# A change to a kernel

A Trainium2 kernel in raw Bass. Each change is traced through the code before it is run; then its result is given, and at the end why.

## The inputs

From the reference program:

~~~python
kernel_name = 'mk_decoder_postln_d1_seqx_r8_16c136'
~~~

The reference program's inputs, by name, type and shape:

~~~text
x: float32 [16, 128, 128]
ctx_1024: float32 [16, 128, 128]
mask_BxS2_bk0: bool [16, 128]
L0_attn_W_in: float32 [128, 384]
L0_attn_b_in: float32 [384]
L0_attn_short_w: float32 [384, 3]
L0_attn_short_b: float32 [384]
L0_attn_inner_w: float32 [128, 4]
L0_attn_inner_b: float32 [128]
L0_attn_W_out: float32 [128, 128]
L0_attn_b_out: float32 [128]
L0_xattn_sa_wq: float32 [128, 1024]
L0_xattn_sa_wk: float32 [128, 1024]
L0_xattn_sa_wv: float32 [128, 1024]
L0_xattn_sa_wo: float32 [1024, 128]
L0_xattn_sa_bo: float32 [128]
L0_xattn_ca_wq: float32 [128, 1024]
L0_xattn_ca_wk: float32 [128, 1024]
L0_xattn_ca_wv: float32 [128, 1024]
L0_xattn_ca_wo: float32 [1024, 128]
L0_xattn_ca_bo: float32 [128]
L0_xattn_ln1_g: float32 [128]
L0_xattn_ln1_b: float32 [128]
L0_xattn_ln2_g: float32 [128]
L0_xattn_ln2_b: float32 [128]
L0_xattn_ln3_g: float32 [128]
L0_xattn_ln3_b: float32 [128]
L0_xattn_fc1_w: float32 [128, 512]
L0_xattn_fc1_b: float32 [512]
L0_xattn_fc2_w: float32 [512, 128]
L0_xattn_fc2_b: float32 [128]
L0_ffn_g_e: float32 [16, 128]
L0_ffn_b_e: float32 [16, 128]
L0_ffn_W1_e: float32 [16, 128, 128]
L0_ffn_b1_e: float32 [16, 128]
L0_ffn_W2_e: float32 [16, 128, 128]
L0_ffn_b2_e: float32 [16, 128]
L0_ffn_g_s: float32 [128]
L0_ffn_b_s: float32 [128]
L0_ffn_W1_s: float32 [128, 128]
L0_ffn_b1_s: float32 [128]
L0_ffn_W2_s: float32 [128, 128]
L0_ffn_b2_s: float32 [128]
~~~

## The kernel

This version passes the check below. Parts that the changes do not touch are left out, as marked.

~~~python
from contextlib import ExitStack
from itertools import count
import numpy as np
import concourse.bass as bass
from concourse import mybir
F32 = mybir.dt.float32
F32R = mybir.dt.float32r
BF16 = mybir.dt.bfloat16
U8 = mybir.dt.uint8
ALU = mybir.AluOpType
ACT = mybir.ActivationFunctionType
NSEQ, L, D = 16, 128, 128
H, DH = 16, 64
# ... lines 14 to 19 stand in the diff
T = NSEQ * L
PAIR = 2
NPAIR = NSEQ // PAIR
PCOLS = PAIR * L
HQ = 4
QUADS = PAIR * H // HQ
UNITS = H // 2
# ... lines 27 to 33 stand in the diff
HIDDEN_AHEAD = 2
FF_LOADS = 14
def wait(engine, sem, value):
    if value > 0:
        engine.wait_ge(sem, value)
def f32(ap):
    return ap.bitcast(F32)
class Split:
    def __init__(self, hi, lo):
        self.hi, self.lo = hi, lo
def mm_split(nc, out, w, wsel, x, xsel, first=True):
    nc.tensor.matmul(out, w.hi[wsel], x.hi[xsel], start=first, stop=False)
    nc.tensor.matmul(out, w.hi[wsel], x.lo[xsel], start=False, stop=False)
    return nc.tensor.matmul(out, w.lo[wsel], x.hi[xsel], start=False, stop=True)
class Kernel:
    def __init__(self, nc, io):
        self.nc, self.io = nc, io
    def sb(self, ctx, name, shape, dt=F32):
        return ctx.enter_context(self.nc.sbuf_tensor(name, shape, dt))
    def split(self, ctx, name, shape):
        return Split(self.sb(ctx, name + "_hi", shape, F32R), self.sb(ctx, name + "_lo", shape, F32R))
    def banks(self, ctx, tag):
        return [ctx.enter_context(self.nc.psum_tensor(f"{tag}_bank{i}", [128, 512], F32)) for i in range(8)]
    def sems(self, ctx, tag, names):
        return [ctx.enter_context(self.nc.semaphore(f"{tag}_{n}")) for n in names.split()]
def allocate(k, ctx):
    sb, split = k.sb, k.split
    k.ident = sb(ctx, "ident", [128, 128])
    k.half_neg = sb(ctx, "half_neg", [128, NSEQ])
    k.rows = {n: sb(ctx, "row_" + n, [128, 128]) for n in
              "sa_bo ca_bo ln1_g ln1_b ln2_g ln2_b fc2_b".split()}
    k.x1 = sb(ctx, "x1", [128, NSEQ, 128])
    k.xres = sb(ctx, "xres", [128, NSEQ, 128])
    k.x1T = split(ctx, "x1T", [128, T])
# ... lines 68 to 78 stand in the diff
def allocate_feed_forward(k, ctx):
    sb = k.sb
    k.fc1 = k.split(ctx, "fc1", [128, FF])
    k.fc1_b = sb(ctx, "fc1_b", [128, FF // 128])
    k.fc2 = sb(ctx, "fc2", [128, FF // 128, 128])
# ... lines 84 to 90 left out
    k.ff_ld, k.ff_hi, k.ff_lo = k.sems(ctx, "ffw", "ld hi lo")
def load_feed_forward(k, sp, fc1_raw, w1_raw):
    nc, io = k.nc, k.io
# ... lines 94 to 106 left out
    return engine.dma_start(dst, src_row.partition_broadcast(dst.shape[0]))
def setup_and_mixer(k):
    nc, io = k.nc, k.io
    with ExitStack() as ctx:
        xT = Split(*(part[:].rearrange("p (b l) -> p b l", b=NSEQ) for part in (k.x2T.hi, k.x2T.lo)))
# ... lines 112 to 124 stand in the diff
        b_in = k.sb(ctx, "b_in", [128, 3])
        bias = k.sb(ctx, "conv_bias", [128, 3])
        early = k.sb(ctx, "early", [128, 3, 2])
        tap_b = k.sb(ctx, "tap_b", [128, 3, 3])
# ... lines 129 to 132 left out
        C = k.sb(ctx, "C", [128, 2, 3, GRP, L])
# ... lines 134 to 136 left out
        R = k.sb(ctx, "R", [128, GRP, 128])
        N1 = k.sb(ctx, "N1", [128, GRP, 128])
        stats = k.sb(ctx, "stats", [128, NSEQ, 6])
        mv = k.sb(ctx, "mv", [128, NSEQ, 2])
# ... lines 141 to 166 stand in the diff
            return slice(g * GCOLS, (g + 1) * GCOLS)
        def ticks(stages):
            for tick in range(NGRP + 2):
                for stage, behind in stages:
                    if 0 <= tick - behind < NGRP:
                        stage(tick - behind)
        @block.sync
        def _(sp):
            sp.dma_start(w_in[:], io["W_in"]).then_inc(ld_win, 16)
            for c in range(3):
                part = np.s_[:, c * D:(c + 1) * D]
                row_broadcast(nc, sp, tap_rows[:, :, c * D:(c + 1) * D], io["short_wT"][part]).then_inc(ld_taps[c], 16)
                if c == 0:
                    sp.dma_start(xT_raw[:, seqs(0), :], io["xT"][:, seqs(0), :]).then_inc(ld_x0, 16)
            sp.dma_start(taps[:], io["short_w"].rearrange("(c p) j -> p c j", p=128)).then_inc(ld_small, 16)
            sp.dma_start(short_b[:], io["short_bT"]).then_inc(ld_small, 16)
            sp.dma_start(b_in[:], io["b_inT"]).then_inc(ld_small, 16)
            sp.dma_start(inner[:], io["inner_w"]).then_inc(ld_small, 16)
            sp.dma_start(inner_b[:], io["inner_b"].rearrange("(p o) -> p o", o=1)).then_inc(ld_small, 16)
            sp.dma_start(xT_raw[:, GRP:, :], io["xT"][:, GRP:, :]).then_inc(ld_x, 16)
            row_broadcast(nc, sp, b_out[:], io["b_out"]).then_inc(ld_tok, 16)
            sp.dma_start(w_out[:], io["W_out"]).then_inc(ld_tok, 16)
            sp.dma_start(k.xres[:], io["x"].rearrange("b p d -> p b d")).then_inc(ld_tok, 16)
# ... lines 190 to 208 stand in the diff
                nc.scalar.activation(xT.hi[:, seqs(g), 2:], xT_raw[:, seqs(g), :], ACT.Copy).then_inc(xhi, 1)
            act.wait_ge(zeros_ok, 1)
            nc.scalar.activation(xT.hi[:, :, 0:2], zeros[:], ACT.Copy).then_inc(pads_ok, 1)
            nc.scalar.activation(xT.lo[:, :, 0:2], zeros[:], ACT.Copy).then_inc(pads_ok, 1)
            for c in range(3):
                act.wait_ge(w3_ok, c + 1)
                part = np.s_[:, :, c * D:(c + 1) * D]
                nc.scalar.activation(w3.hi[part], w3_raw[part], ACT.Copy).then_inc(whi, 1)
                if c == 0:
                    x_high(0)
            act.wait_ge(bias_ok, 1)
            def next_x_high(g):
                if g + 1 < NGRP:
                    x_high(g + 1)
            def projected(g):
                for c in range(3):
                    act.wait_ge(c_mm, 3 * g + c + 1)
                    wait(act, y_ok, g - 1)
                    nc.scalar.activation(C[:, g % 2, c], bank(C_BANKS[c]), ACT.Identity,
                                         bias=bias[:, c:c + 1]).then_inc(c_ok, 1)
            def normal(g):
                act.wait_ge(shift_ok, g + 1)
                wait(act, xT_mm, g)
                wait(act, res_ok, 2 * g)
                for b in range(GRP):
                    s = g * GRP + b
                    last = nc.scalar.activation(N1[:, b], R[:, b], ACT.Identity, bias=shift[:, s:s + 1],
                                                scale=rstd[:, s:s + 1])
                last.then_inc(n_ok, 1)
# ... lines 238 to 259 stand in the diff
            nc.gpsimd.memset(k.ident[:], 0.0).then_inc(ident0, 1)
            pool.wait_ge(ident0, 1)
            nc.gpsimd.affine_select(out=k.ident[:], in_=k.ident[:], compare_op=ALU.not_equal, fill=1.0, base=0,
                                    pattern=[[-1, 128]], channel_multiplier=1).then_inc(ident_ok, 1)
            nc.gpsimd.memset(KV[:], 0.0).then_inc(consts_ok, 1)
            nc.gpsimd.memset(k.half_neg[:], -0.5).then_inc(consts_ok, 1)
            pool.wait_ge(early_ok, 2)
            pool.wait_ge(consts_ok, 2)
            def keys_values(g):
                pool.wait_ge(c_ok, 3 * (g + 1))
                part = C[:, g % 2, :, :, 0:2]
                nc.gpsimd.tensor_tensor(part, part, early[:].unsqueeze(2).to_broadcast([128, 3, GRP, 2]),
                                        ALU.add).then_inc(fix_ok, 1)
                pool.wait_ge(fix_ok, g + 1)
                wait(pool, g_ok, g)
                nc.gpsimd.tensor_tensor(KV[:, :, 3:], C[:, g % 2, 1], C[:, g % 2, 2], ALU.mult).then_inc(kv_ok, 1)
            def gate(g):
                pool.wait_ge(g_ok, g + 1)
                wait(pool, o_mm, g)
                nc.gpsimd.tensor_tensor(yT[:], C[:, g % 2, 0], G[:], ALU.mult).then_inc(y_ok, 1)
            def output_bias(g):
                pool.wait_ge(ld_tok, 48)
                nc.gpsimd.tensor_tensor(k.xres[:, seqs(g), :], k.xres[:, seqs(g), :],
                                        b_out[:].unsqueeze(1).to_broadcast([128, GRP, 128]),
                                        ALU.add).then_inc(xb_ok, 1)
            def inverse_deviation(g):
                pool.wait_ge(mv_ok, g + 1)
                nc.gpsimd.tensor_tensor(rstd[:, seqs(g)], mv[:, seqs(g), 1], k.half_neg[:, 0:GRP],
                                        ALU.pow).then_inc(rstd_ok, 1)
            def residuals(g):
                pool.wait_ge(ld_rows, 16 * ROWS)
                pool.wait_ge(n_ok, g + 1)
                pool.wait_ge(xlo, g + 1)
                for dst, row in ((k.xres, k.rows["sa_bo"]), (k.x1, ln3_b)):
                    nc.gpsimd.tensor_tensor(dst[:, seqs(g), :], N1[:], row[:].unsqueeze(1).to_broadcast([128, GRP, 128]),
                                            ALU.add).then_inc(res_ok, 1)
            ticks([(keys_values, 0), (residuals, 2), (inverse_deviation, 1), (gate, 0), (output_bias, 0)])
        @block.vector
        def _(vec):
            def x_low(g):
                vec.wait_ge(xhi, g + 1)
                nc.vector.tensor_tensor(xT.lo[:, seqs(g), 2:], xT_raw[:, seqs(g), :], f32(xT.hi[:, seqs(g), 2:]),
                                        ALU.subtract).then_inc(xlo, 1)
            vec.wait_ge(ld_win, 16)
            for c in range(3):
                vec.wait_ge(ld_taps[c], 16)
                part = np.s_[:, :, c * D:(c + 1) * D]
                nc.vector.tensor_tensor(w3_raw[part], w_in[:, c * D:(c + 1) * D].unsqueeze(1).to_broadcast([128, 3, D]),
                                        tap_rows[part], ALU.mult).then_inc(w3_ok, 1)
                vec.wait_ge(whi, c + 1)
                nc.vector.tensor_tensor(w3.lo[part], w3_raw[part], f32(w3.hi[part]), ALU.subtract).then_inc(wlo, 1)
                if c == 0:
                    x_low(0)
            vec.wait_ge(ld_small, 16 * 5)
            nc.vector.tensor_tensor(tap_b[:], taps[:], b_in[:].unsqueeze(2).to_broadcast([128, 3, 3]),
                                    ALU.mult).then_inc(tapb_ok, 1)
            vec.wait_ge(tapb_ok, 1)
            nc.vector.tensor_scalar(early[:, :, 1], tap_b[:, :, 0], -1.0, None, ALU.mult).then_inc(early_ok, 1)
            vec.wait_ge(early_ok, 1)
            nc.vector.tensor_tensor(early[:, :, 0], early[:, :, 1], tap_b[:, :, 1], ALU.subtract).then_inc(early_ok, 1)
            nc.vector.tensor_tensor(short_b[:], short_b[:], tap_b[:, :, 2], ALU.add).then_inc(tapb_ok, 1)
            vec.wait_ge(early_ok, 2)
            vec.wait_ge(tapb_ok, 2)
            nc.vector.tensor_tensor(bias[:], short_b[:], early[:, :, 0], ALU.subtract).then_inc(bias_ok, 1)
            links = count(1)
            def next_x_low(g):
                if g + 1 < NGRP:
                    x_low(g + 1)
            def inner_convolution(g):
                vec.wait_ge(kv_ok, g + 1)
                wait(vec, y_ok, g)
                nc.vector.tensor_scalar(G[:], KV[:, :, 3:3 + L], inner[:, 3:4], inner_b[:, 0:1],
                                        ALU.mult, ALU.add).then_inc(link, 1)
                for j in range(3):
                    vec.wait_ge(link, next(links))
                    nc.vector.scalar_tensor_tensor(G[:], KV[:, :, j:j + L], inner[:, j:j + 1], G[:],
                                                   ALU.mult, ALU.add).then_inc(link if j < 2 else g_ok, 1)
            def residual(g):
                vec.wait_ge(o_mm, g + 1)
                vec.wait_ge(xb_ok, g + 1)
                wait(vec, n_ok, g)
                nc.vector.tensor_tensor(R[:], bank(OUT_BANK), k.xres[:, seqs(g), :], ALU.add).then_inc(r_ok, 1)
                vec.wait_ge(r_ok, g + 1)
                for b in range(GRP):
                    last = nc.vector.bn_stats(stats[:, g * GRP + b], R[:, b])
                last.then_inc(link, 1)
                vec.wait_ge(link, next(links))
                for b in range(GRP):
                    last = nc.vector.bn_aggr(mv[:, g * GRP + b], stats[:, g * GRP + b])
                last.then_inc(link, 1)
                vec.wait_ge(link, next(links))
                nc.vector.tensor_scalar(mv[:, seqs(g), 1], mv[:, seqs(g), 1], EPS, None, ALU.add).then_inc(mv_ok, 1)
            def mean_shift(g):
                vec.wait_ge(rstd_ok, g + 1)
                nc.vector.scalar_tensor_tensor(shift[:, seqs(g)], mv[:, seqs(g), 0], -1.0, rstd[:, seqs(g)],
                                               ALU.mult, ALU.mult).then_inc(shift_ok, 1)
            def x1_low(g):
# ... lines 357 to 385 stand in the diff
            pe.wait_ge(pads_ok, 2)
            def projections(g):
                pe.wait_ge(xlo, g + 1)
                for c in range(3):
                    if g == 0:
                        pe.wait_ge(wlo, c + 1)
                    wait(pe, c_ok, 3 * g + c - 2)
                    for j in range(3):
                        out = bank(C_BANKS[c])
                        w = np.s_[:, j, c * D:(c + 1) * D]
                        hi, lo = (part[:, seqs(g), j:j + L] for part in (xT.hi, xT.lo))
# ... lines 397 to 399 left out
                    last.then_inc(c_mm, 1)
            def output(g):
                pe.wait_ge(ld_tok, 48)
                pe.wait_ge(y_ok, g + 1)
                wait(pe, r_ok, g)
                for b in range(GRP):
                    last = nc.tensor.matmul(banks[OUT_BANK][:, b * 128:(b + 1) * 128], yT[:, b, :], w_out[:],
                                            start=True, stop=True)
                last.then_inc(o_mm, 1)
            def x1_transposes(g):
                pe.wait_ge(n_ok, g + 1)
                wait(pe, x1lo, g)
# ... lines 412 to 427 stand in the diff
    k.hT = (k.V[:].rearrange("p b (c l) -> p (b c l)", l=128).rearrange("p (c b l) -> p c b l", b=GRP, l=128),
            k.P[:])
    k.late_banks = k.banks(ctx, "late")
    k.fc1_mm, k.h_ok, k.fc2_mm = k.sems(ctx, "late", "fc1_mm h_ok fc2_mm")
def hidden(k, pe, g, blocks=range(FF // 128)):
    for c in blocks:
        wait(pe, k.h_ok, 4 * g + c - 3)
        mm_split(k.nc, k.late_banks[c][:], k.fc1, np.s_[:, c * 128:(c + 1) * 128], k.x1T,
                 np.s_[:, g * GCOLS:(g + 1) * GCOLS]).then_inc(k.fc1_mm, 1)
# ... lines 437 to 448 left out
                                      k.fc2[:, c, :], start=(c == 0), stop=(c == FF // 128 - 1))
    last.then_inc(k.fc2_mm, 1)
def attentions(k):
    nc = k.nc
# ... lines 453 to 459 stand in the diff
        negmax = k.sb(ctx, "at_negmax", [128, 2, HQ])
        total = k.sb(ctx, "at_total", [128, 2, HQ])
        inv = k.sb(ctx, "at_inv", [128, 2, HQ])
        R = k.sb(ctx, "at_R", [128, PAIR, 128])
        N = k.sb(ctx, "at_N", [128, PAIR, 128])
        X = k.sb(ctx, "at_X", [128, PAIR, 128])
        stats = k.sb(ctx, "at_stats", [128, PAIR, 6])
# ... lines 467 to 481 stand in the diff
        V0_STEPS = (6, 7)
        WO_STEP, XT_STEP = 3, 6
        def att(t):
            return t // NPAIR
        def first_seq(t):
            return t % NPAIR * PAIR
        def cols(t, n=PCOLS, off=0):
# ... lines 489 to 515 stand in the diff
                for h in range(HQ):
                    last = nc.tensor.transpose(banks[PT_BANK][:, h * 128:(h + 1) * 128], P[:, g % P_RING, h, :],
                                               k.ident[:])
                last.then_inc(t_mm, 1)
            def p_v(t, n, g):
                b, hq = g % PAIR, g // PAIR
                wait(pe, pt_ok, n + 1)
                wait(pe, v_ok, 4 * t + (2 if hq < 2 else 4))
                wait(pe, o_ok, n)
                for h in range(HQ):
                    part = 64 * (h % 2)
# ... lines 527 to 529 left out
                last.then_inc(pv_mm, 1)
            def v_half(i, t, b, half):
                wait(pe, v_ok, i)
                mm_split(nc, banks[V_BANK][:], keys_T[att(t)], np.s_[:, cols(t, 128, b * 128)], values_w[att(t)],
                         np.s_[:, half * 512:(half + 1) * 512]).then_inc(v_mm, 1)
            def out_proj(t):
                wait(pe, o_ok, QUADS * (t + 1))
                wait(pe, xT_lo, t)
                for b in range(PAIR):
                    for c in range(H // 2):
                        last = nc.tensor.matmul(banks[W_BANK][:, b * 128:(b + 1) * 128], OT[:, b, c, :],
                                                out_w[att(t)][:, c, :],
                                                start=(c == 0), stop=(c == H // 2 - 1))
                last.then_inc(wo_mm, 1)
            def x_transposes(t):
                wait(pe, x_ok, t + 1)
                for b in range(PAIR):
                    last = nc.tensor.transpose(banks[W_BANK][:, b * 128:(b + 1) * 128], X[:, b, :], k.ident[:])
                last.then_inc(xT_mm, 1)
# ... lines 549 to 559 stand in the diff
                    if g == WO_STEP and exists(t - 1):
                        out_proj(t - 1)
                    back = 1 if g < PV_LAG else 0
                    if exists(t - back):
                        p_v(t - back, n - PV_LAG, (g - PV_LAG) % QUADS)
                    if g in V1_STEPS:
                        b = V1_STEPS.index(g)
                        v_half(4 * t + 2 + b, t, b, 1)
                    if g in V0_STEPS and exists(t + 1):
                        b = V0_STEPS.index(g)
# ... lines 570 to 577 stand in the diff
                pair(t)
            N_ALL = QUADS * 2 * NPAIR
            pe.wait_ge(k.ff_lo, 2)
            pe.wait_ge(xT_lo, NPAIR + 2)
            for n in range(N_ALL, N_ALL + PV_LAG):
                if n - T_LAG < N_ALL:
                    transposes(n - T_LAG, (n - T_LAG) % QUADS)
                if n == N_ALL + 1:
                    pe.wait_ge(exp_ok, N_ALL)
# ... lines 587 to 590 left out
            pe.wait_ge(xT_lo, NPAIR + 4)
            hidden(k, pe, 1)
            x_transposes(2 * NPAIR - 1)
            fc2_sum(k, pe, 0)
        @block.scalar
        def _(act):
            def exps(n, g):
                wait(act, max_ok, n + 1)
                for h in range(HQ):
                    last = nc.scalar.activation(P[:, g % P_RING, h, :], S[:, g % 2, h, :], ACT.Exp, scale=-1.0,
# ... lines 601 to 615 stand in the diff
                nc.scalar.activation(V[:, b, half * 512:(half + 1) * 512], banks[V_BANK][:], ACT.Copy).then_inc(v_ok, 1)
            def xT_high(t):
                wait(act, xT_mm, t + 1)
                nc.scalar.activation(results[att(t)].hi[:, cols(t)], banks[W_BANK][:, 0:PCOLS],
                                     ACT.Copy).then_inc(xT_hi, 1)
            def o_out(n, g):
                b, hq = g % PAIR, g // PAIR
                wait(act, pv_mm, n + 1)
                nc.scalar.activation(OT[:, b, 2 * hq:2 * hq + 2, :],
                                     banks[O_BANK][:, 0:256].rearrange("p (c l) -> p c l", c=2),
                                     ACT.Copy).then_inc(o_ok, 1)
            def behind(t, g):
                n = QUADS * t + g
                if g >= PV_LAG or exists(t - 1):
# ... lines 630 to 639 stand in the diff
                if g in V0_STEPS and exists(t + 1):
                    b = V0_STEPS.index(g)
                    v_out(4 * t + 4 + b, t + 1, b, 0)
                if g == XT_STEP and exists(t - 1):
                    xT_high(t - 1)
            def pair(t):
                for g in range(QUADS):
                    if g > 0:
                        behind(t, g - 1)
                    elif exists(t - 1):
                        behind(t - 1, QUADS - 1)
                    exps(QUADS * t + g, g)
                if t == NPAIR:
                    weights_high()
            def weights_high():
# ... lines 655 to 662 stand in the diff
                pair(t)
            behind(2 * NPAIR - 1, QUADS - 1)
            N_ALL = QUADS * 2 * NPAIR
            for n in range(N_ALL - PV_LAG, N_ALL):
                o_out(n, n % QUADS)
            for g in range(HIDDEN_AHEAD):
                gelu_hidden(k, act, g)
            xT_high(2 * NPAIR - 1)
        @block.vector
        def _(vec):
# ... lines 673 to 694 stand in the diff
            def pt_out(n, g):
                wait(vec, t_mm, n + 1)
                wait(vec, pv_mm, n - 1)
                nc.vector.tensor_copy(PT[:, g % 2], banks[PT_BANK][:]).then_inc(pt_ok, 1)
            def residual(t):
                wait(vec, wo_mm, t + 1)
                nc.vector.tensor_tensor(R[:], banks[W_BANK][:, 0:PCOLS].rearrange("p (b d) -> p b d", b=PAIR),
                                        k.xres[:, first_seq(t):first_seq(t) + PAIR, :], ALU.add).then_inc(r_ok, 1)
                wait(vec, r_ok, t + 1)
# ... lines 704 to 711 left out
                nc.vector.tensor_scalar(mv[:, :, 1], mv[:, :, 1], EPS, None, ALU.add).then_inc(mv_ok, 1)
            def normalise(t):
                wait(vec, rstd_ok, t + 1)
# ... lines 715 to 717 left out
                last.then_inc(n_ok, 1)
            def xT_low(t):
                wait(vec, xT_hi, t + 1)
                out = results[att(t)]
                nc.vector.tensor_tensor(out.lo[:, cols(t)], banks[W_BANK][:, 0:PCOLS], f32(out.hi[:, cols(t)]),
                                        ALU.subtract).then_inc(xT_lo, 1)
            def pair(t):
                for g in range(QUADS):
                    n = QUADS * t + g
# ... lines 727 to 737 stand in the diff
                        residual(t - 1)
                    if g == WO_STEP + 1 and exists(t - 1):
                        normalise(t - 1)
                    if g == XT_STEP and exists(t - 1):
                        xT_low(t - 1)
                if t == NPAIR:
                    weights_low()
            def weights_low():
                vec.wait_ge(k.ff_hi, 2)
# ... lines 747 to 754 stand in the diff
            reciprocals(N_ALL - 1, (N_ALL - 1) % QUADS)
            for n in range(N_ALL - T_LAG, N_ALL):
                pt_out(n, n % QUADS)
            residual(2 * NPAIR - 1)
            normalise(2 * NPAIR - 1)
            xT_low(2 * NPAIR - 1)
        @block.gpsimd
        def _(pool):
            def normalise(n, g):
                wait(pool, inv_ok, n + 1)
                tile = P[:, g % P_RING]
                nc.gpsimd.tensor_tensor(tile, tile, inv[:, g % 2].unsqueeze(2).to_broadcast([128, HQ, 128]),
                                        ALU.mult).then_inc(norm_ok, 1)
            def inverse_deviation(t):
                wait(pool, mv_ok, t + 1)
                nc.gpsimd.tensor_tensor(rstd[:], mv[:, :, 1], k.half_neg[:, 0:PAIR], ALU.pow).then_inc(rstd_ok, 1)
            def row(r):
                return r[:].unsqueeze(1).to_broadcast([128, PAIR, 128])
            def affine(t):
                wait(pool, n_ok, t + 1)
                nc.gpsimd.tensor_tensor(N[:], N[:], row(gains[att(t)]), ALU.mult).then_inc(gain_ok, 1)
                wait(pool, gain_ok, t + 1)
                wait(pool, xT_mm, t)
                nc.gpsimd.tensor_tensor(X[:], N[:], row(shifts[att(t)]), ALU.add).then_inc(x_ok, 1)
            def next_residual(t):
                pool.wait_ge(x_ok, t + 1)
                nc.gpsimd.tensor_tensor(k.xres[:, first_seq(t):first_seq(t) + PAIR, :], X[:], row(next_biases[att(t)]),
                                        ALU.add).then_inc(res_ok, 1)
# ... lines 783 to 799 left out
def feed_forward(k):
    nc, io = k.nc, k.io
    with ExitStack() as ctx:
        sb = k.sb
# ... lines 804 to 826 left out
        banks = k.late_banks
# ... lines 828 to 834 left out
        mvs, rstd_ok, nrm = (k.sems(ctx, "ff", " ".join(f"{n}{i}" for i in range(4)))
                             for n in ("moments", "rstd", "normal"))
        shift1_ok, shift2_ok, shift3_ok = k.sems(ctx, "ff", "shift1_ok shift2_ok shift3_ok")
        shift_ok = {1: shift1_ok, 2: shift2_ok, 3: shift3_ok}
# ... lines 839 to 843 left out
        def ticks(stages):
            for tick in range(NGRP + 10):
                for stage, behind in stages:
                    if 0 <= tick - behind < NGRP:
                        stage(tick - behind)
        def first(step):
# ... lines 850 to 853 left out
        def _(sp):
# ... lines 855 to 876 left out
        def _(pe):
# ... lines 878 to 929 left out
        def _(act):
            def normal(g, i, dst, src):
                act.wait_ge(shift_ok[i], g + 1)
                for b in range(GRP):
                    s = g * GRP + b
                    last = nc.scalar.activation(dst[:, b], src[:, b], ACT.Identity, bias=shift[:, i, s:s + 1],
                                                scale=rstd[:, i, s:s + 1])
# ... lines 937 to 942 left out
            def output(g):
# ... lines 944 to 965 left out
        def _(vec):
# ... lines 967 to 978 left out
            def mean_shift(g, i):
# ... lines 980 to 1031 left out
            def experts_sums():
# ... lines 1033 to 1043 left out
                vec.wait_ge(link, next(links))
# ... lines 1045 to 1058 left out
        def _(pool):
# ... lines 1060 to 1064 left out
            def inverse_deviation(g, i):
                pool.wait_ge(mvs[i], g + 1)
                nc.gpsimd.tensor_tensor(rstd[:, i, seqs(g)], mv[:, i, seqs(g), 1], k.half_neg[:, 0:GRP],
                                        ALU.pow).then_inc(rstd_ok[i], 1)
# ... lines 1069 to 1071 left out
            def experts_gain(g):
# ... lines 1073 to 1075 left out
                nc.gpsimd.tensor_tensor(w1e[:, es, :], w1e[:, es, :],
                                        k.gainT[:, es].unsqueeze(2).to_broadcast([128, EQ, 128]),
                                        ALU.mult).then_inc(w1e_ok, 1)
# ... lines 1079 to 1094 left out
def layouts(a):
    tall = {"x": a["x"], "xT": a["x"].transpose(2, 0, 1),
            "ctxT": a["ctx_1024"].transpose(2, 0, 1).reshape(D, T),
            "mask": a["mask_BxS2_bk0"],
            "short_wT": a["L0_attn_short_w"].T, "short_bT": a["L0_attn_short_b"].reshape(3, D).T,
            "b_inT": a["L0_attn_b_in"].reshape(3, D).T,
            "fc1_bT": a["L0_xattn_fc1_b"].reshape(FF // D, D).T, "b1_eT": a["L0_ffn_b1_e"].T,
            "g_eT": a["L0_ffn_g_e"].T, "b_eT": a["L0_ffn_b_e"].T}
# ... lines 1103 to 1111 stand in the diff
    for n in "W1_e W2_e b2_e g_s b_s W1_s b1_s W2_s b2_s".split():
        tall[n] = a["L0_ffn_" + n]
    return {n: np.ascontiguousarray(v) for n, v in tall.items()}
def kernel(**inputs):
    from concourse import bacc
    from concourse.bass_utils import run_bass_kernel_spmd
    nc = bacc.Bacc("TRN2", target_bir_lowering=False, num_devices=1)
    arrays = layouts({n: np.asarray(v) for n, v in inputs.items()})
    io = {n: nc.dram_tensor("in_" + n, v.shape, mybir.dt.from_np(v.dtype), kind="ExternalInput").ap()
          for n, v in arrays.items()}
# ... lines 1122 to 1126 left out
~~~

## The check

Each version is built for the chip and then run in the instruction-level simulator with its race detector on. The run must end, and the outputs must be finite and agree with the reference within bounds. A version can fail by a data race, a semaphore race, a deadlock, NaN or inf, wrong values, a read of memory that it has not written, or a refusal by the build. The simulator fills memory that was never written with NaN and refuses most reads of bytes that still belong to an earlier tile.

## Change 1, to the kernel above

~~~diff
--- before.py
+++ after.py
@@ -14,6 +14,8 @@
 INNER = H * DH
 FF = 512
 NEXP = 16
+RAW_SLOTS = 4
+WEIGHTS = ("sa_wq", "sa_wk", "sa_wv", "ca_wq", "ca_wk", "ca_wv")
 EPS = 1e-5
 NEG_SCALE = -(DH ** -0.5)
 MASKED = 2.0 ** 100
@@ -27,7 +29,7 @@
 GRP = 4
 NGRP = NSEQ // GRP
 GCOLS = GRP * L
-Y_AHEAD, T_LAG, PV_LAG = 4, 2, 3
+QK_AHEAD, T_LAG, PV_LAG = 4, 2, 3
 P_RING = 4
 EQ, QUADRANT = 4, 32
 FC2_BANK = 4
@@ -68,11 +70,8 @@
 def allocate_attention(k, ctx):
     sb, split = k.sb, k.split
     k.maskb = sb(ctx, "maskb", [128, T], BF16)
-    k.m_sa = split(ctx, "m_sa", [128, H, 128])
-    k.m_ca = split(ctx, "m_ca", [128, H, 128])
-    k.wv_sa = split(ctx, "wv_sa", [128, INNER])
+    k.weights = {n: split(ctx, n, [128, INNER]) for n in WEIGHTS}
     k.wo_sa = sb(ctx, "wo_sa", [128, H // 2, 128])
-    k.wv_ca = split(ctx, "wv_ca", [128, INNER])
     k.wo_ca = sb(ctx, "wo_ca", [128, H // 2, 128])
     k.x2T = split(ctx, "x2T", [128, NSEQ * (L + 2)])
     k.ctxT = split(ctx, "ctxT", [128, T])
@@ -112,13 +111,12 @@
         zeros = k.sb(ctx, "zeros", [128, NSEQ, 2])
         xT_raw = k.x1
         c_raw = k.sb(ctx, "c_raw", [128, T])
-        wv_raw = k.sb(ctx, "wv_raw", [128, 2, INNER])
+        w_raw = k.sb(ctx, "w_raw", [128, RAW_SLOTS, INNER])
         w3_raw = k.sb(ctx, "w3_raw", [128, 3, 3 * D])
         w_in = k.sb(ctx, "w_in", [128, 3 * D])
         tap_rows = k.sb(ctx, "tap_rows", [128, 3, 3 * D])
         w3 = k.split(ctx, "w3", [128, 3, 3 * D])
         w_out = k.sb(ctx, "w_out", [128, D])
-        qkT = k.sb(ctx, "qkT", [128, 2, H // 2, 128])
         mask_raw = k.sb(ctx, "mask_raw", [128, T], U8)
         taps = k.sb(ctx, "taps", [128, 3, 3])
         short_b = k.sb(ctx, "short_b", [128, 3])
@@ -141,26 +139,23 @@
         rstd = k.sb(ctx, "rstd", [128, NSEQ])
         shift = k.sb(ctx, "mean_shift", [128, NSEQ])
         banks = k.banks(ctx, "mix")
-        C_BANKS, OUT_BANK, XT_BANK, M_BANKS = (0, 1, 2), 3, 4, (5, 6)
-        (ld_x0, ld_x, ld_win, ld_small, ld_tok, ld_qk, ld_wv, ld_rows, ld_keep, ld_ctx, ld_mask, ident0,
+        C_BANKS, OUT_BANK, XT_BANK = (0, 1, 2), 3, 4
+        (ld_x0, ld_x, ld_win, ld_small, ld_tok, ld_rows, ld_keep, ld_ctx, ld_mask, ident0,
          ident_ok, zeros_ok,
-         consts_ok, pads_ok, xhi, xlo, w3_ok, whi, wlo, raw_hi, kept_ok, mm_m, m_hi, m_lo, tapb_ok, early_ok,
-         bias_ok, c_mm, c_ok, fix_ok, kv_ok, g_ok, y_ok, link, o_mm, r_ok, mv_ok, rstd_ok, shift_ok,
-         n_ok, xT_mm, x1hi, x1lo, xb_ok, res_ok) = k.sems(ctx, "mix", """ld_x0 ld_x ld_win ld_small ld_tok ld_qk ld_wv
+         consts_ok, pads_ok, xhi, xlo, w3_ok, whi, wlo, raw_hi, kept_ok, tapb_ok, early_ok,
+         bias_ok, w_hi, c_mm, c_ok, fix_ok, kv_ok, g_ok, y_ok, link, o_mm, r_ok, mv_ok, rstd_ok, shift_ok,
+         n_ok, xT_mm, x1hi, x1lo, xb_ok, res_ok) = k.sems(ctx, "mix", """ld_x0 ld_x ld_win ld_small ld_tok
             ld_rows ld_keep ld_ctx ld_mask ident0 ident_ok zeros_ok
-            consts_ok pads_ok xhi xlo w3_ok whi wlo raw_hi kept_ok mm_m m_hi m_lo tapb_ok early_ok bias_ok
+            consts_ok pads_ok xhi xlo w3_ok whi wlo raw_hi kept_ok tapb_ok early_ok bias_ok w_hi
             c_mm c_ok fix_ok kv_ok g_ok y_ok link o_mm r_ok mv_ok rstd_ok shift_ok n_ok xT_mm x1hi
             x1lo xb_ok res_ok""")
+        ld_w = k.sems(ctx, "mix", " ".join("ld_" + n for n in WEIGHTS))
         ld_taps = k.sems(ctx, "mix", "ld_tap0 ld_tap1 ld_tap2")
         block = ctx.enter_context(nc.Block())
         ROWS = 1 + len(k.rows)
-        MQ = H // HQ
-        weights = ((k.m_sa, k.wv_sa), (k.m_ca, k.wv_ca))
+        WEIGHT_TURNS = ((0, 1), (2, 3), (4,), (5,))
         def bank(i):
             return banks[i][:].rearrange("p (b l) -> p b l", b=GRP)
-        def heads(i):
-            first = i % MQ // 2 * 2 * HQ
-            return slice(first + i % 2, first + 2 * HQ, 2)
         def seqs(g):
             return slice(g * GRP, (g + 1) * GRP)
         def cols(g):
@@ -190,19 +185,15 @@
             row_broadcast(nc, sp, ln3_b[:], io["ln3_b"]).then_inc(ld_rows, 16)
             for n, tile in k.rows.items():
                 row_broadcast(nc, sp, tile[:], io[n]).then_inc(ld_rows, 16)
-            sp.dma_start(wv_raw[:, 0], io["sa_wv"]).then_inc(ld_wv, 16)
             sp.dma_start(c_raw[:], io["ctxT"]).then_inc(ld_ctx, 16)
-            sp.dma_start(wv_raw[:, 1], io["ca_wv"]).then_inc(ld_wv, 16)
-            sp.wait_ge(mm_m, MQ)
-            sp.dma_start(qkT[:, 0], io["ca_wqT"].rearrange("(c p) d -> p c d", p=128)).then_inc(ld_qk, 16)
-            sp.dma_start(qkT[:, 1], io["ca_wkT"].rearrange("(c p) d -> p c d", p=128)).then_inc(ld_qk, 16)
+            for i, n in enumerate(WEIGHTS):
+                wait(sp, kept_ok, i - RAW_SLOTS + 2 if i >= RAW_SLOTS else 0)
+                sp.dma_start(w_raw[:, i % RAW_SLOTS], io[n]).then_inc(ld_w[i], 16)
             sp.dma_start(k.wo_sa[:], io["sa_wo"].rearrange("(c p) n -> p c n", p=128)).then_inc(ld_keep, 16)
             sp.dma_start(k.wo_ca[:], io["ca_wo"].rearrange("(c p) n -> p c n", p=128)).then_inc(ld_keep, 16)
             sp.wait_ge(ld_keep, 32)
         @block.scalar
         def _(act):
-            act.dma_start(qkT[:, 0], io["sa_wqT"].rearrange("(c p) d -> p c d", p=128)).then_inc(ld_qk, 16)
-            act.dma_start(qkT[:, 1], io["sa_wkT"].rearrange("(c p) d -> p c d", p=128)).then_inc(ld_qk, 16)
             row_broadcast(nc, act, mask_raw[:], io["mask"].rearrange("b p -> (b p)")).then_inc(ld_mask, 16)
             def x_high(g):
                 act.wait_ge(ld_x if g else ld_x0, 16)
@@ -238,22 +229,16 @@
             def x1_high(g):
                 act.wait_ge(xT_mm, g + 1)
                 nc.scalar.activation(k.x1T.hi[:, cols(g)], banks[XT_BANK][:], ACT.Copy).then_inc(x1hi, 1)
-            def m_high(g):
-                for i in (2 * g, 2 * g + 1):
-                    act.wait_ge(mm_m, i + 1)
-                    m = weights[i // MQ][0]
-                    nc.scalar.activation(m.hi[:, heads(i), :], bank(M_BANKS[i % 2]),
-                                         ACT.Copy, scale=NEG_SCALE).then_inc(m_hi, 1)
-            def raw_high(g):
-                if g < 2:
-                    act.wait_ge(ld_wv, 32)
-                    wv = weights[g][1]
-                    nc.scalar.activation(wv.hi[:], wv_raw[:, g], ACT.Copy).then_inc(raw_hi, 1)
-                else:
+            def weights_high(g):
+                for i in WEIGHT_TURNS[g]:
+                    act.wait_ge(ld_w[i], 16)
+                    nc.scalar.activation(k.weights[WEIGHTS[i]].hi[:], w_raw[:, i % RAW_SLOTS], ACT.Copy).then_inc(w_hi, 1)
+            def ctx_high(g):
+                if g >= 2:
                     act.wait_ge(ld_ctx, 16)
                     half = np.s_[:, (g - 2) * T // 2:(g - 1) * T // 2]
                     nc.scalar.activation(k.ctxT.hi[half], c_raw[half], ACT.Copy).then_inc(raw_hi, 1)
-            ticks([(next_x_high, 0), (projected, 0), (x1_high, 2), (m_high, 0), (raw_high, 1), (normal, 1)])
+            ticks([(next_x_high, 0), (projected, 0), (x1_high, 2), (weights_high, 0), (ctx_high, 1), (normal, 1)])
         @block.gpsimd
         def _(pool):
             nc.gpsimd.memset(zeros[:], 0.0).then_inc(zeros_ok, 1)
@@ -357,29 +342,23 @@
                 vec.wait_ge(x1hi, g + 1)
                 nc.vector.tensor_tensor(k.x1T.lo[:, cols(g)], banks[XT_BANK][:], f32(k.x1T.hi[:, cols(g)]),
                                         ALU.subtract).then_inc(x1lo, 1)
-            def m_low(g):
-                for i in (2 * g, 2 * g + 1):
-                    vec.wait_ge(m_hi, i + 1)
-                    m = weights[i // MQ][0]
-                    part = np.s_[:, heads(i), :]
-                    nc.vector.scalar_tensor_tensor(m.lo[part], bank(M_BANKS[i % 2]), NEG_SCALE, f32(m.hi[part]),
-                                                   ALU.mult, ALU.subtract).then_inc(m_lo, 1)
-            def raw_low(g):
+            def weights_low(g):
                 if g == 0:
                     vec.wait_ge(ld_mask, 16)
                     nc.vector.tensor_scalar(k.maskb[:], mask_raw[:], MASKED, None,
                                             ALU.mult).then_inc(kept_ok, 1)
-                if g < 2:
-                    vec.wait_ge(raw_hi, g + 1)
-                    wv = weights[g][1]
-                    nc.vector.tensor_tensor(wv.lo[:], wv_raw[:, g], f32(wv.hi[:]), ALU.subtract).then_inc(kept_ok, 1)
-                else:
-                    vec.wait_ge(raw_hi, g + 1)
+                for i in WEIGHT_TURNS[g]:
+                    vec.wait_ge(w_hi, i + 1)
+                    w = k.weights[WEIGHTS[i]]
+                    nc.vector.tensor_tensor(w.lo[:], w_raw[:, i % RAW_SLOTS], f32(w.hi[:]), ALU.subtract).then_inc(kept_ok, 1)
+            def ctx_low(g):
+                if g >= 2:
+                    vec.wait_ge(raw_hi, g - 1)
                     half = np.s_[:, (g - 2) * T // 2:(g - 1) * T // 2]
                     nc.vector.tensor_tensor(k.ctxT.lo[half], c_raw[half], f32(k.ctxT.hi[half]),
                                             ALU.subtract).then_inc(kept_ok, 1)
-            ticks([(next_x_low, 0), (residual, 1), (x1_low, 2), (inner_convolution, 0), (mean_shift, 1), (m_low, 0),
-                   (raw_low, 1)])
+            ticks([(next_x_low, 0), (residual, 1), (x1_low, 2), (inner_convolution, 0), (mean_shift, 1), (weights_low, 0),
+                   (ctx_low, 1)])
         @block.tensor
         def _(pe):
             pe.wait_ge(ident_ok, 1)
@@ -412,16 +391,7 @@
                 for b in range(GRP):
                     last = nc.tensor.transpose(banks[XT_BANK][:, b * 128:(b + 1) * 128], N1[:, b, :], k.ident[:])
                 last.then_inc(xT_mm, 1)
-            def weight_products(g):
-                for i in (2 * g, 2 * g + 1):
-                    pe.wait_ge(ld_qk, 32 * (i // MQ + 1))
-                    wait(pe, m_lo, i - 1)
-                    for c in range(HQ):
-                        wq, wk = (qkT[i % 2 * DH:(i % 2 + 1) * DH, j, i % MQ // 2 * HQ + c, :] for j in range(2))
-                        last = nc.tensor.matmul(banks[M_BANKS[i % 2]][:, c * 128:(c + 1) * 128], wk, wq,
-                                                start=True, stop=True)
-                    last.then_inc(mm_m, 1)
-            ticks([(projections, 0), (output, 1), (x1_transposes, 2), (weight_products, 0)])
+            ticks([(projections, 0), (output, 1), (x1_transposes, 2)])
 def allocate_late(k, ctx):
     k.V = k.sb(ctx, "V", [128, PAIR, INNER])
     k.P = k.sb(ctx, "P", [128, P_RING, HQ, 128])
@@ -453,7 +423,8 @@
     with ExitStack() as ctx:
         fc1_raw = k.sb(ctx, "fc1_raw", [128, FF])
         w1_raw = k.sb(ctx, "w1_raw", [128, 128])
-        y = k.split(ctx, "at_y", [128, PAIR, H, 128])
+        q = k.sb(ctx, "at_q", [128, H // 2, PCOLS])
+        kk = k.sb(ctx, "at_k", [128, H // 2, PCOLS])
         PT = k.sb(ctx, "at_PT", [128, 2, HQ * 128])
         S = k.sb(ctx, "at_S", [128, 2, HQ, 128])
         OT = k.sb(ctx, "at_OT", [128, PAIR, H // 2, 128])
@@ -467,15 +438,16 @@
         mv = k.sb(ctx, "at_mv", [128, PAIR, 2])
         rstd = k.sb(ctx, "at_rstd", [128, PAIR])
         V, P, banks = k.V, k.P, k.late_banks
-        Y_BANK, S_BANK, PT_BANK, O_BANK, V_BANK, W_BANK = (0, 1), (2, 3), 4, 5, 6, 7
-        (y_mm, y_hi, y_lo, s_mm, max_ok, exp_ok, inv_ok, norm_ok, t_mm, pt_ok, pv_mm, o_ok, v_mm, v_ok,
+        QK_BANK, S_BANK, PT_BANK, O_BANK, V_BANK, W_BANK = (0, 1), (2, 3), 4, 5, 6, 7
+        (qk_mm, q_ok, k_ok, s_mm, max_ok, exp_ok, inv_ok, norm_ok, t_mm, pt_ok, pv_mm, o_ok, v_mm, v_ok,
          wo_mm, r_ok, st_ok, mv_ok, rstd_ok, n_ok, gain_ok, x_ok, res_ok, xT_mm, xT_hi,
-         xT_lo) = k.sems(ctx, "at", """y_mm y_hi y_lo s_mm max_ok exp_ok inv_ok norm_ok t_mm pt_ok pv_mm o_ok
+         xT_lo) = k.sems(ctx, "at", """qk_mm q_ok k_ok s_mm max_ok exp_ok inv_ok norm_ok t_mm pt_ok pv_mm o_ok
              v_mm v_ok wo_mm r_ok st_ok mv_ok rstd_ok n_ok gain_ok x_ok res_ok xT_mm xT_hi
              xT_lo""")
         block = ctx.enter_context(nc.Block())
         queries_T, keys_T = (k.x1T, k.x2T), (k.x1T, k.ctxT)
-        heads_m, values_w, out_w = (k.m_sa, k.m_ca), (k.wv_sa, k.wv_ca), (k.wo_sa, k.wo_ca)
+        queries_w, keys_w, values_w = (tuple(k.weights[a + n] for a in ("sa_", "ca_")) for n in ("wq", "wk", "wv"))
+        out_w = (k.wo_sa, k.wo_ca)
         gains, shifts = (k.rows["ln1_g"], k.rows["ln2_g"]), (k.rows["ln1_b"], k.rows["ln2_b"])
         next_biases, results = (k.rows["ca_bo"], k.rows["fc2_b"]), (k.x2T, k.x1T)
         V1_STEPS = (3, 4)
@@ -489,27 +461,36 @@
             return slice(first_seq(t) * L + off, first_seq(t) * L + off + n)
         def exists(t):
             return 0 <= t < 2 * NPAIR
+        def score_bank(b, h):
+            col = b * 256 + h // 2 * 128
+            return banks[S_BANK[h % 2]][:, col:col + 128]
         @block.sync
         def _(sp):
             load_feed_forward(k, sp, fc1_raw, w1_raw)
         @block.tensor
         def _(pe):
-            def y_unit(t, u):
+            def qk_unit(t, u):
                 n = UNITS * t + u
-                wait(pe, y_lo, n - 1)
+                w, x = ((queries_w, queries_T), (keys_w, keys_T))[u % 2]
+                wait(pe, (q_ok, k_ok)[u % 2], n // 2)
+                if t >= NPAIR and u == 0:
+                    wait(pe, xT_lo, t - NPAIR + 1)
                 for j in range(2):
-                    last = mm_split(nc, banks[Y_BANK[u % 2]][:, j * PCOLS:(j + 1) * PCOLS], heads_m[att(t)],
-                                    np.s_[:, 2 * u + j, :], keys_T[att(t)], np.s_[:, cols(t)])
-                last.then_inc(y_mm, 1)
+                    hp = u // 2 * 2 + j
+                    last = mm_split(nc, banks[QK_BANK[u % 2]][:, j * PCOLS:(j + 1) * PCOLS], w[att(t)],
+                                    np.s_[:, hp * 128:(hp + 1) * 128], x[att(t)], np.s_[:, cols(t)])
+                last.then_inc(qk_mm, 1)
             def scores(t, g):
-                n, b, hq = QUADS * t + g, g % PAIR, g // PAIR
-                wait(pe, y_lo, UNITS * t + 2 * hq + 2)
-                if hq == 0:
-                    wait(pe, xT_lo, t - NPAIR + 1)
-                out = banks[S_BANK[g % 2]][:]
-                wait(pe, max_ok, n - 1)
-                mm_split(nc, out, queries_T[att(t)], np.s_[:, cols(t, 128, b * 128)], y,
-                         np.s_[:, b, HQ * hq:HQ * (hq + 1), :]).then_inc(s_mm, 1)
+                hq = g // PAIR
+                wait(pe, q_ok, UNITS // 2 * t + hq + 1)
+                wait(pe, k_ok, UNITS // 2 * t + hq + 1)
+                wait(pe, max_ok, QUADS * t + g)
+                for b in range(PAIR):
+                    for h in range(HQ):
+                        hp, rows = 2 * hq + h // 2, slice(64 * (h % 2), 64 * (h % 2) + 64)
+                        last = nc.tensor.matmul(score_bank(b, h), q[rows, hp, b * 128:(b + 1) * 128],
+                                                kk[rows, hp, b * 128:(b + 1) * 128], start=True, stop=True)
+                last.then_inc(s_mm, 1)
             def transposes(n, g):
                 wait(pe, norm_ok, n + 1)
                 wait(pe, pt_ok, n)
@@ -549,11 +530,12 @@
             def pair(t):
                 for g in range(QUADS):
                     n = QUADS * t + g
-                    scores(t, g)
-                    if g + Y_AHEAD < UNITS:
-                        y_unit(t, g + Y_AHEAD)
+                    if g % PAIR == 0:
+                        scores(t, g)
+                    if g + QK_AHEAD < UNITS:
+                        qk_unit(t, g + QK_AHEAD)
                     elif exists(t + 1):
-                        y_unit(t + 1, g + Y_AHEAD - UNITS)
+                        qk_unit(t + 1, g + QK_AHEAD - UNITS)
                     back = 1 if g < T_LAG else 0
                     if exists(t - back):
                         transposes(n - T_LAG, (g - T_LAG) % QUADS)
@@ -570,8 +552,8 @@
                         v_half(4 * t + 4 + b, t + 1, b, 0)
                     if g == XT_STEP and exists(t - 1):
                         x_transposes(t - 1)
-            for u in range(Y_AHEAD):
-                y_unit(0, u)
+            for u in range(QK_AHEAD):
+                qk_unit(0, u)
             for b in range(PAIR):
                 v_half(b, 0, b, 0)
             for t in range(2 * NPAIR):
@@ -601,15 +583,13 @@
                                                 bias=negmax[:, g % 2, h:h + 1],
                                                 accum_out=total[:, g % 2, h:h + 1])
                 last.then_inc(exp_ok, 1)
-            def y_high(t, u):
-                n = UNITS * t + u
-                wait(act, y_mm, n + 1)
-                wait(act, s_mm, QUADS * (t - 1) + 2 * (u // 2) + 2)
-                for b in range(PAIR):
-                    last = nc.scalar.activation(
-                        y.hi[:, b, 2 * u:2 * u + 2, :],
-                        banks[Y_BANK[u % 2]][:].rearrange("p (h b l) -> p b h l", h=2, b=PAIR)[:, b], ACT.Copy)
-                last.then_inc(y_hi, 1)
+            def q_out(t, u):
+                if u % 2 == 0:
+                    wait(act, qk_mm, UNITS * t + u + 1)
+                    wait(act, s_mm, (QUADS * (t - 1) + u) // PAIR + 1)
+                    nc.scalar.activation(q[:, u:u + 2, :],
+                                         banks[QK_BANK[0]][:].rearrange("p (h l) -> p h l", h=2),
+                                         ACT.Copy, scale=NEG_SCALE).then_inc(q_ok, 1)
             def v_out(i, t, b, half):
                 wait(act, v_mm, i + 1)
                 wait(act, pv_mm, QUADS * (t - 1) + (4 if half == 0 else 8))
@@ -630,10 +610,10 @@
                     if g == PV_LAG:
                         wait(act, wo_mm, t)
                     o_out(n - PV_LAG, (g - PV_LAG) % QUADS)
-                if g + Y_AHEAD < UNITS:
-                    y_high(t, g + Y_AHEAD)
+                if g + QK_AHEAD < UNITS:
+                    q_out(t, g + QK_AHEAD)
                 elif exists(t + 1):
-                    y_high(t + 1, g + Y_AHEAD - UNITS)
+                    q_out(t + 1, g + QK_AHEAD - UNITS)
                 if g in V1_STEPS:
                     b = V1_STEPS.index(g)
                     v_out(4 * t + 2 + b, t, b, 1)
@@ -655,8 +635,8 @@
                 act.wait_ge(k.ff_ld, 16 * FF_LOADS)
                 nc.scalar.activation(k.fc1.hi[:], fc1_raw[:], ACT.Copy).then_inc(k.ff_hi, 1)
                 nc.scalar.activation(k.w1.hi[:], w1_raw[:], ACT.Copy, scale=k.gainT[:, NEXP:]).then_inc(k.ff_hi, 1)
-            for u in range(Y_AHEAD):
-                y_high(0, u)
+            for u in range(QK_AHEAD):
+                q_out(0, u)
             for b in range(PAIR):
                 v_out(b, 0, b, 0)
             for t in range(2 * NPAIR):
@@ -673,22 +653,19 @@
             def reciprocals(n, g):
                 wait(vec, exp_ok, n + 1)
                 nc.vector.reciprocal(inv[:, g % 2], total[:, g % 2]).then_inc(inv_ok, 1)
-            def y_low(t, u):
-                n = UNITS * t + u
-                wait(vec, y_hi, n + 1)
-                for b in range(PAIR):
-                    last = nc.vector.tensor_tensor(
-                        y.lo[:, b, 2 * u:2 * u + 2, :],
-                        banks[Y_BANK[u % 2]][:].rearrange("p (h b l) -> p b h l", h=2, b=PAIR)[:, b],
-                        f32(y.hi[:, b, 2 * u:2 * u + 2, :]), ALU.subtract)
-                last.then_inc(y_lo, 1)
+            def k_out(t, u):
+                if u % 2 == 1:
+                    wait(vec, qk_mm, UNITS * t + u + 1)
+                    wait(vec, s_mm, (QUADS * (t - 1) + u - 1) // PAIR + 1)
+                    nc.vector.tensor_copy(kk[:, u - 1:u + 1, :],
+                                          banks[QK_BANK[1]][:].rearrange("p (h l) -> p h l", h=2)).then_inc(k_ok, 1)
             def maxima(t, n, g):
-                wait(vec, s_mm, n + 1)
+                wait(vec, s_mm, n // PAIR + 1)
                 wait(vec, exp_ok, n - 1)
                 b = g % PAIR
                 for h in range(HQ):
                     last = nc.vector.tensor_tensor_reduce(
-                        S[:, g % 2, h, :], banks[S_BANK[g % 2]][:, h * 128:(h + 1) * 128],
+                        S[:, g % 2, h, :], score_bank(b, h),
                         k.maskb[:, cols(t, 128, b * 128)], scale=1.0, scalar=3.0e38, op0=ALU.add, op1=ALU.min,
                         accum_out=negmax[:, g % 2, h:h + 1])
                 last.then_inc(max_ok, 1)
@@ -727,11 +704,11 @@
                     if exists(t - (g < 1)):
                         reciprocals(n - 1, (g - 1) % QUADS)
                     maxima(t, n, g)
-                    u = g - 1 + Y_AHEAD
+                    u = g - 1 + QK_AHEAD
                     if u < UNITS and (g > 0 or exists(t - 1)):
-                        y_low(t, u)
+                        k_out(t, u)
                     elif u >= UNITS and exists(t + 1):
-                        y_low(t + 1, u - UNITS)
+                        k_out(t + 1, u - UNITS)
                     if exists(t - (g < T_LAG)):
                         pt_out(n - T_LAG, (g - T_LAG) % QUADS)
                     if g == WO_STEP and exists(t - 1):
@@ -747,8 +724,8 @@
                 nc.vector.tensor_tensor(k.fc1.lo[:], fc1_raw[:], f32(k.fc1.hi[:]), ALU.subtract).then_inc(k.ff_lo, 1)
                 nc.vector.scalar_tensor_tensor(k.w1.lo[:], w1_raw[:], k.gainT[:, NEXP:], f32(k.w1.hi[:]),
                                                ALU.mult, ALU.subtract).then_inc(k.ff_lo, 1)
-            for u in range(Y_AHEAD):
-                y_low(0, u)
+            for u in range(QK_AHEAD):
+                k_out(0, u)
             for t in range(2 * NPAIR):
                 pair(t)
             N_ALL = QUADS * 2 * NPAIR
@@ -1103,9 +1080,7 @@
     for n in "W_in short_w inner_w inner_b W_out b_out".split():
         tall[n] = a["L0_attn_" + n]
     for s in ("sa", "ca"):
-        for n in ("wq", "wk"):
-            tall[f"{s}_{n}T"] = a[f"L0_xattn_{s}_{n}"].T
-        for n in ("wv", "wo", "bo"):
+        for n in ("wq", "wk", "wv", "wo", "bo"):
             tall[f"{s}_{n}"] = a[f"L0_xattn_{s}_{n}"]
     for n in "ln1_g ln1_b ln2_g ln2_b ln3_g ln3_b fc1_w fc2_w fc2_b".split():
         tall[n] = a["L0_xattn_" + n]
~~~

### Trace

1. Hunks in order.
- Constants: RAW_SLOTS=4, six WEIGHTS, QK_AHEAD=4.
- allocate_attention: `k.weights` replaces m_sa, m_ca, wv_sa, wv_ca.
- Mixer buffers: w_raw [128,4,1024] replaces wv_raw and qkT. M_BANKS is gone, `w_hi` and six `ld_w` arrive.
- SP and ACT loads are rewritten, with a slot wait on `kept_ok`.
- ACT: weights_high, ctx_high. DVE: weights_low, ctx_low. PE: weight_products is removed.
- Attention: q and kk replace y. Banks 0,1 hold projections and banks 2,3 hold scores. Semaphores are qk_mm, q_ok, k_ok.
- score_bank, qk_unit, scores, q_out, k_out and maxima are new or reindexed. layouts hands over wq and wk untransposed.

2. Space. Persistent before: m_sa and m_ca at 2×8 KiB each give 32 KiB, wv at 8 KiB each gives 16, so 48 KiB. After: six pairs at 8 KiB, again 48. Mixer before: 8 + 8 KiB; after: 16 KiB. Attention: y took 32 KiB, q and kk take 16. There is no growth anywhere.

3. Is a w_raw slot overwritten early? `wait(sp, kept_ok, i - RAW_SLOTS + 2 ...)` gives 2 for i=4 and 3 for i=5. DVE increments kept_ok for the mask (1), w0 (2), w1 (3), and ctx_low first runs at tick 3. w0's low part follows `vec.wait_ge(w_hi, i + 1)`, so ACT has read slot 0 as well. Slots 0 and 1 are free when refilled.

4. Could that SP wait cycle? kept_ok=3 needs weights_low(0) at tick 0, hence ld_w[0], ld_w[1], ld_mask and inner_convolution(0). All those loads, plus ctx and tokens, are issued before i=4. Only the i=5 load, wo_sa and wo_ca come later, and nothing printed in this block but SP waits on ld_keep. weights_high(2) waits for ld_w[4], which needs only tick-0 work. No cycle.

5. Context: ctx_high(2) raises raw_hi to 1 and ctx_low(2) waits `g - 1` = 1; for g=3 both are 2. Each `ld_w[i]` gets one DMA of 16. w_hi order is 0..5 on ACT, matching i+1. DMA source sa_wq is [128,1024], as the old `(c p) d` view of its transpose implies.

6. Projection indices. u=0: hp 0,1 of q; u=1: hp 0,1 of k; u=6: hp 6,7 of q; u=7: hp 6,7 of k. q_out writes `q[:, u:u+2]`, k_out writes `kk[:, u-1:u+1]`; both match `u // 2 * 2 + j`. The bank holds 2×256 columns and `"p (h l) -> p h l", h=2` gives l=256. The two accumulation groups in a bank run one after the other, so the second start clears nothing still accumulating.

7. Projection bank reuse: unit n waits `n // 2`. n=8 waits q_ok 4 (units 0,2,4,6); n=9 waits k_ok 4 (units 1,3,5,7). All earlier evacuations are covered.

8. Is q or kk overwritten before scores read it? t=1,u=0: (0+0)//2+1 = 1; t=1,u=7 in k_out: 6//2+1 = 4; t=2,u=1: 8//2+1 = 5. scores increments s_mm four times per pair, one per hq, so each value is exactly the last reader. The increment sits on the last of eight matmuls; matmuls complete in program order per the Trainium skill's TensorE page, so it covers both row halves.

9. Are the row tiles a PSUM conflict? Even h uses partitions 0-63 and bank 2, odd h uses 64-127 and bank 3. The Trainium skill's PSUM page forbids different row tiles in one bank at once; `S_BANK[h % 2]` separates them. Columns b*256 + (h//2)*128 are 0,128,256,384, so each bank is filled without overlap. Every product has start=True and no accumulation partner. Operands start at partition 0 or 64, both fp32, output fp32: legal.

10. Score overwrite: `wait(pe, max_ok, QUADS * t + g)` at g=2 needs 2, that is both sequences of hq 0. maxima(n) waits `n // PAIR + 1`: n=0,1 need 1; n=2,3 need 2; n=127 needs 64, the total. No PE write meets a DVE read.

11. The weaker s_mm wait may have guarded the P ring. exps(n) reuses the slot of n-4, read by transposes(n-4). For odd n the scores are issued at step n-1, after step n-2 issued transposes(n-4): just enough. DVE also ran pt_out(n-3), which waits t_mm n-2, before maxima(n). For inv, reciprocals(n) follows pt_out(n-2), hence norm_ok n-1, so normalise(n-2) is finished. S and negmax keep `exp_ok, n - 1`. These hold.

12. Deadlock, first trips. PE prelude: unit 2 waits q_ok 1, unit 3 waits k_ok 1, both given by the ACT and DVE preludes. g=0: scores, unit 4 (q_ok 2). g=1: unit 5 (k_ok 2). g=2: scores needs max_ok 2; maxima(1) follows reciprocals(0), which needs exps(0) only. Unit 6 needs q_ok 3 from q_out(0,4), placed before exps(1), waiting qk_mm 5. g=3: unit 7 needs k_ok 3 from k_out(0,5) at DVE step 2, after maxima(2), waiting qk_mm 6.

13. g=4: scores needs max_ok 4. maxima(3) needs exps(2), and DVE's earlier pt_out(0) needs transposes(0) of PE step 2. Unit (1,0) needs q_ok 4 from behind(0,2). g=6: max_ok 6 needs exps(4), behind(0,3) and v_half at step 3, plus pt_out(2) fed by PE step 4. All are earlier PE steps. g=7: unit (1,3) needs k_ok 5 from k_out(1,1), DVE step 6. scores(1,0) needs max_ok 8, k_ok 5, q_ok 5, all fed by step 7 or earlier. At steps 3 and 6 of later pairs DVE runs residual and xT_low after maxima, and PE issues their feeders in those same steps. The schedule progresses.

14. Cross attention: scores lost its xT_lo wait. Queries are now read in qk_unit, which has `wait(pe, xT_lo, t - NPAIR + 1)` at u==0: t=8 needs 1, t=15 needs 8 (xT_low(7), issued in pair 8, while the unit runs in pair 14). Keys come from ctxT, finished in the earlier block. xT_high(8) overwriting x1T follows xT_mm 9, after every self-attention read on PE.

15. Values: NEG_SCALE moves into q_out once and kk is unscaled, so the product has the old sign. Head 4*hq+h sits at hp 2hq+h//2, half h%2, the natural order p_v expects. fp32 scores from split projections should not lose precision materially.

16. Tail: hidden writes banks 2 and 3 after `pe.wait_ge(exp_ok, N_ALL)`; banks 0,1 were cleared by the q_ok and k_ok waits of the last scores. Lines 587-590 and the feed-forward buffers are left out and not guessed at.

17. No fault is found. The riskiest new access is the score write into banks 2 and 3 from two row tiles for two sequences; `S_BANK[h % 2]` and `wait(pe, max_ok, QUADS * t + g)` close it. The forecast is a pass, with remaining doubt in the unprinted lines.

Verdict before the run: it passes the check (chance of passing: 88 in 100).

### Result

The version passed the check. It also gave the right result on a Trainium2 chip.

## Why change 1 passed

A near version failed with a data race:

~~~text
PsumBankConflict: PSUM bank conflict (core 0): DVE READ(late_bank2) and the earlier PE WRITE(late_bank2) both use PSUM bank 2, partitions 0-31, and nothing orders them: the earlier instruction is PE instruction #183 and engine DVE is only synchronized with PE instructions through #174.
Prior Instruction I-694 :  PE Matmult out=[dt.float32@late_bank2_set+384:[[512, 128], [1, 128]]] in=[dt.float32@at_k_set+384:[[2048, 64], [1, 128]], dt.float32@at_q_set+384:[[2048, 64], [1, 128]]] start_tensor_calc=True stop_tensor_calc=True tile_size=(64, 128) tile_position=(0, 0) 
[cut]
~~~

From that version to this one (the hunks that bear on the fault; one other is left out):

~~~diff
--- before.py
+++ after.py
@@ -462,6 +462,6 @@
         def exists(t):
             return 0 <= t < 2 * NPAIR
-        def score_bank(g, h):
-            col = g % 2 * 256 + h // 2 * 128
+        def score_bank(b, h):
+            col = b * 256 + h // 2 * 128
             return banks[S_BANK[h % 2]][:, col:col + 128]
         @block.sync
@@ -482,12 +482,13 @@
                 last.then_inc(qk_mm, 1)
             def scores(t, g):
-                n, b, hq = QUADS * t + g, g % PAIR, g // PAIR
+                hq = g // PAIR
                 wait(pe, q_ok, UNITS // 2 * t + hq + 1)
                 wait(pe, k_ok, UNITS // 2 * t + hq + 1)
-                wait(pe, max_ok, n - 1)
-                for h in range(HQ):
-                    hp, rows = 2 * hq + h // 2, slice(64 * (h % 2), 64 * (h % 2) + 64)
-                    last = nc.tensor.matmul(score_bank(g, h), q[rows, hp, b * 128:(b + 1) * 128],
-                                            kk[rows, hp, b * 128:(b + 1) * 128], start=True, stop=True)
+                wait(pe, max_ok, QUADS * t + g)
+                for b in range(PAIR):
+                    for h in range(HQ):
+                        hp, rows = 2 * hq + h // 2, slice(64 * (h % 2), 64 * (h % 2) + 64)
+                        last = nc.tensor.matmul(score_bank(b, h), q[rows, hp, b * 128:(b + 1) * 128],
+                                                kk[rows, hp, b * 128:(b + 1) * 128], start=True, stop=True)
                 last.then_inc(s_mm, 1)
             def transposes(n, g):
@@ -530,5 +531,6 @@
                 for g in range(QUADS):
                     n = QUADS * t + g
-                    scores(t, g)
+                    if g % PAIR == 0:
+                        scores(t, g)
                     if g + QK_AHEAD < UNITS:
                         qk_unit(t, g + QK_AHEAD)
@@ -655,14 +657,14 @@
                 if u % 2 == 1:
                     wait(vec, qk_mm, UNITS * t + u + 1)
-                    wait(vec, s_mm, QUADS * (t - 1) + u + 1)
+                    wait(vec, s_mm, (QUADS * (t - 1) + u - 1) // PAIR + 1)
                     nc.vector.tensor_copy(kk[:, u - 1:u + 1, :],
                                           banks[QK_BANK[1]][:].rearrange("p (h l) -> p h l", h=2)).then_inc(k_ok, 1)
             def maxima(t, n, g):
-                wait(vec, s_mm, n + 1)
+                wait(vec, s_mm, n // PAIR + 1)
                 wait(vec, exp_ok, n - 1)
                 b = g % PAIR
                 for h in range(HQ):
                     last = nc.vector.tensor_tensor_reduce(
-                        S[:, g % 2, h, :], score_bank(g, h),
+                        S[:, g % 2, h, :], score_bank(b, h),
                         k.maskb[:, cols(t, 128, b * 128)], scale=1.0, scalar=3.0e38, op0=ALU.add, op1=ALU.min,
                         accum_out=negmax[:, g % 2, h:h + 1])
~~~

The easiest place to break was the pair of score banks. `score_bank` picks the bank by `h % 2`, so every quad writes banks 2 and 3, and DVE reads both. Separate columns do not help: the Trainium skill's PSUM page says two engines collide on one bank and 32-partition quadrant even at disjoint columns.

The kept line is `wait(pe, max_ok, QUADS * t + g)`, with `scores` called only at even `g`. At t=0, g=2 it demands `max_ok` 2, so both earlier reads of banks 2 and 3 are finished. In turn `wait(vec, s_mm, n // PAIR + 1)` admits DVE only after all eight matmuls.

The near version issued scores per `g` and waited `max_ok, n - 1`. For n=1 that is 0, no wait. The named write agrees: output +384 is 256+128, so odd `g` and h=2, and `at_k_set+384` is hp 1 (256) plus b=1 (128), which fits scores(0,1). The DVE reader is likely `maxima` for n=0, synchronised through #174. After #174, six matmuls of unit 4 and then h=0, 1, 2 of scores(0,1) reach #183.

Before the change, `S_BANK[g % 2]` gave consecutive quads different banks, so the same `n - 1` wait was enough.

The trace in hindsight. The forecast was right. Step 10 decided it, with the bank map of step 9: g=2 needs `max_ok` 2, and the last `maxima`, n=127, needs `s_mm` 64. Step 17 named that same access as the riskiest. Step 16 rested partly on left-out lines around the first `hidden` call, and step 5 inferred the weight shape from the old rearranged view. The result settles the doubts on SBUF space, on progress of the schedule in steps 12 and 13, on precision within the bounds, and on the unprinted lines, for the simulator run; the chip run separately shows a right result there.

To carry over. When a change spreads one work item over PSUM banks that used to alternate between items, recount the write-after-read wait by bank and 32-partition quadrant, not by column: each PE write must wait for every other engine's reads of all banks it now touches, where they share a quadrant.
